# A change to a kernel

A Trainium2 kernel in raw Bass. Each change is traced through the code before it is run; then its result is given, and at the end why.

## The inputs

From the reference program:

~~~python
kernel_name = 'mk_conv_attn_hybrid_d4_conv_nchw512_r4_86b449'
~~~

The reference program's inputs, by name, type and shape:

~~~text
x: float32 [16, 128, 32, 32]
L0_conv_conv_w: float32 [128, 8, 3, 3]
L0_conv_bn1_gamma: float32 [128]
L0_conv_bn1_beta: float32 [128]
L0_conv_bn2_gamma: float32 [128]
L0_conv_bn2_beta: float32 [128]
L0_conv_prelu_a: float32 [128]
L1_conv_w_qkv: float32 [384, 128]
L1_conv_w_dw: float32 [384, 1, 5, 5]
L1_conv_w_pw: float32 [48, 8, 8]
L1_conv_w_proj: float32 [128, 256]
L1_conv_bn_gamma: float32 [128]
L1_conv_bn_beta: float32 [128]
L2_attn_wq_s: float32 [128, 128]
L2_attn_wk_s: float32 [128, 128]
L2_attn_wv_r: float32 [128, 32]
L2_attn_wq_r: float32 [128, 128]
L2_attn_wk_ret: float32 [16, 16]
L2_attn_w_out: float32 [128, 128]
L2_ffn_router_w: float32 [11, 128]
L2_ffn_W1: float32 [6, 128, 341]
L2_ffn_b1: float32 [6, 341]
L2_ffn_W2: float32 [6, 341, 128]
L2_ffn_b2: float32 [6, 128]
L3_attn_Wq: float32 [128, 4096]
L3_attn_bq: float32 [4096]
L3_attn_Wk: float32 [128, 1024]
L3_attn_bk: float32 [1024]
L3_attn_Wv: float32 [128, 1024]
L3_attn_bv: float32 [1024]
L3_attn_Wo: float32 [1024, 128]
L3_attn_bo: float32 [128]
L3_ffn_gate_w: float32 [1, 128, 8]
L3_ffn_experts: float32 [8, 128, 128]
~~~

## The kernel

This version passes the check below. Parts that the changes do not touch are left out, as marked.

~~~python
from contextlib import ExitStack
import concourse.bass as bass
from concourse import mybir
F32 = mybir.dt.float32
BF16 = mybir.dt.bfloat16
ALU = mybir.AluOpType
ACT = mybir.ActivationFunctionType
AX = mybir.AxisListType
C = 128
B = 16
HW = 32
N = HW * HW
T = B * N
CH = 512
# ... lines 15 to 17 left out
    def __init__(self, eng, sem, base=0):
        self.eng, self.sem, self.base, self.n = eng, sem, base, 0
# ... lines 20 to 23 left out
class Mem:
# ... lines 25 to 33 left out
    def sb(self, name, shape, dt=F32):
        return self.ctx.enter_context(self.nc.sbuf_tensor(f"{self.tag}_{name}", shape, dt))
    def ps(self, name, shape, dt=F32):
        return self.ctx.enter_context(self.nc.psum_tensor(f"{self.tag}_{name}", shape, dt))
    def sem(self, name):
        self.sems.append(self.nc.alloc_semaphore(f"{self.tag}_{name}"))
        return self.sems[-1]
# ... lines 41 to 44 left out
def block_mask(g, out, k):
    cols = out.shape[1]
    view = out.rearrange("p (b k) -> p b k", k=k)
# ... lines 48 to 54 left out
        s = m.sem("step")
# ... lines 56 to 73 left out
def phase_conv(nc, K, D, X):
    P = HW + 2
    TAPS = 9
    CIN = 8
    NW = CIN * TAPS
    with Mem(nc, "conv") as m:
        Y = m.sb("Y", [C, T])
# ... lines 81 to 92 left out
        acc = [m.ps(f"acc{u}", [C, CH]) for u in range(2)]
# ... lines 94 to 105 left out
        acc_ready, stat_done, acc_saved = m.sem("acc_ready"), m.sem("stat_done"), m.sem("acc_saved")
# ... lines 107 to 117 left out
        with nc.Block() as block:
# ... lines 119 to 169 left out
            def _(v):
# ... lines 171 to 228 left out
                with v.Fori(0, NCH // 2) as i:
                    for h in range(2):
                        v.wait_ge(acc_saved, 2 * i + h + 1 + 2)
                        v.bn_stats(stats[:, bass.ds(2 * i + h, 1), :],
                                   Y[:, bass.ds((2 * i + h) * CH, CH)]).then_inc(stat_done, 1)
# ... lines 234 to 260 left out
            def _(a):
# ... lines 262 to 265 left out
                a.sem_inc(acc_saved, 2)
                def signs(b, u):
                    a.activation(img[u][:, 1:HW + 1, 1:HW + 1],
                                 X[:, bass.ds(b * N, N)].rearrange("c (y x) -> c y x", x=HW), ACT.Sign,
                                 bias=sm[:, 9, bass.ds(b, 1)], scale=sm[:, 8, bass.ds(b, 1)]).then_inc(img_ready, 1)
                def save(b, h):
                    a.wait_ge(acc_ready, 2 * b + h + 1)
                    a.copy(Y[:, bass.ds(b * N + h * CH, CH)], acc[h][:, :]).then_inc(acc_saved, 1)
# ... lines 274 to 284 left out
                def affine(b):
                    yb = Y[:, bass.ds(b * N, N)]
                    a.activation(yb, yb, ACT.Identity, bias=sm[:, 10, bass.ds(b, 1)], scale=S2).then_inc(lin_ready, 1)
# ... lines 288 to 301 left out
                for b in (B - 2, B - 1):
                    a.wait_ge(res_ready, b - 1)
                    negative_part(b, b % 2)
# ... lines 305 to 316 stand in the diff
    import numpy as np
    w = w_dw.reshape(16, PARTS, HD, 5, 5).transpose(1, 0, 2, 3, 4).reshape(PARTS, 4, 32, 5, 5)
    w = w[1:]
    out = np.zeros((4, 32, 2, 4, NG), w.dtype)
    seen = set()
    for g, (gy, gx) in enumerate(PLACES):
        for t, (py, px) in enumerate(PATTERN):
            y, x = gy + py, gx + px
# ... lines 325 to 330 stand in the diff
    if not isinstance(value, int) or value > 0:
        eng.wait_ge(sem, value)
def over_batches(eng, batch):
    batch(0, 0, 0)
    batch(1, 1, 0)
    with eng.Fori(1, B // 2 - 1) as i:
        for u in range(2):
# ... lines 338 to 356 stand in the diff
        wqkv = m.sb("wqkv", [C, PARTS, C])
        wproj = m.sb("wproj", [C, 2, C])
        pwt = m.sb("pwt", [C, PARTS, 4, 32])
        dwt = m.sb("dwt", [C, 2, 4, NG])
        taps = m.sb("taps", [C, TAPS])
        wpq = m.sb("wpq", [C, C])
        dwq = m.sb("dwq", [C, N])
        mask32 = m.sb("mask32", [C, 32])
        wagg = m.sb("wagg", [C, 2, 4, NG, 32])
        densel = m.sb("densel", [C, 2, 32])
# ... lines 367 to 369 left out
        rep = m.sb("rep", [C, 2, 4, REP])
        agg = m.sb("agg", [C, 2, N])
        q_base = [m.sb(f"qb{u}", [C, N]) for u in range(2)]
        q_agg = m.sb("qa", [C, N])
        kT = m.sb("kT", [C, 9, C])
        vT = m.sb("vT", [C, 9, C + 2])
        num_w = [m.sb(f"nw{u}", [C, C]) for u in range(3)]
        den_w = [m.sb(f"dw{u}", [C, 32]) for u in range(3)]
        ksum = m.sb("ksum", [C, 1])
        rec = m.sb("rec", [C, CH])
        recs = [m.sb(f"recs{u}", [C, CH]) for u in range(2)]
# ... lines 381 to 392 stand in the diff
        acc_ready, acc_saved = m.sem("acc_ready"), m.sem("acc_saved")
        rep_in = {p: m.sem(f"rep_in{p}") for p in (1, 2)}
        tap_done = m.sem("tap_done")
        tp_ready, tp_saved = m.sem("tp_ready"), m.sem("tp_saved")
        vk_ready, vk_saved = m.sem("vk_ready"), m.sem("vk_saved")
        q_ready = m.sem("q_ready")
        den_ready, den_read, rec_ready = m.sem("den_ready"), m.sem("den_read"), m.sem("rec_ready")
        nb_ready, rb_ready, recs_ready, o_ready = (m.sem(x) for x in ("nb_ready", "rb_ready", "recs_ready", "o_ready"))
        y_mm, y_saved, y_stat = m.sem("y_mm"), m.sem("y_saved"), m.sem("y_stat")
        y_out = [m.sem("y_out0"), m.sem("y_out1")]
        def window(u, p, dy, dx, rows=HW):
            at = MARGIN + dy * SIDE + dx
            return pad[u][:, p, at:at + rows * SIDE].rearrange("c (y x) -> c y x", x=SIDE)[:, :, 0:HW]
        def interior(u, p, row, rows):
            return window(u, p, 2 + row, 2, rows)
# ... lines 408 to 412 left out
        def acc_aggregate(b, last):
            return 12 * b + (6 if last else 12)
        def tp_base(b):
            return 10 * b - 4 if not isinstance(b, int) or b else 0
        def tp_aggregate(b, last):
            return 10 * b + (6 if last else 12)
        def vk_base(b):
            return 2 * b - 1 if not isinstance(b, int) or b else 0
        def vk_aggregate(b, last):
            return 2 * b + (1 if last else 2)
        with nc.Block() as block:
            @block.sync
            def _(sp):
                sp.dma_start(wqkv[:, :, :], D["w_qkvT"]).then_inc(w_in, 16)
                sp.dma_start(wproj[:, :, :], D["w_projT"]).then_inc(w_in, 16)
# ... lines 428 to 430 left out
                def replicate(b, u):
                    for p in (1, 2):
                        sp.wait_ge(acc_saved, 12 * b + 2 * p if not isinstance(b, int) or b else 2 * p + 2)
                        for j in range(4):
                            for t in range(4):
                                sp.dma_start(rep[32 * t:32 * t + 32, p - 1, j, :],
                                             pad[u][32 * j:32 * j + 32, p, SHIFTS[t]:SHIFTS[t] + REP]).then_inc(rep_in[p], 16)
                over_batches(sp, lambda b, u, last: replicate(b, u))
            @block.gpsimd
            def _(g):
# ... lines 441 to 456 left out
                with g.Fori(0, B) as b:
                    for h in range(2):
                        g.wait_ge(y_saved, 2 * b + h + 1)
                        g.dma_start(D["proj"][:, bass.ds(b * N + h * CH, CH)], y[h][:, :]).then_inc(y_out[h], 16)
# ... lines 461 to 463 left out
            def _(pe):
                pe.wait_ge(w_in, 80)
                pe.wait_ge(wagg_ready, 1)
                pe.wait_ge(const_ready, 1)
                def project(b):
# ... lines 469 to 498 stand in the diff
                        c = step[2]
                        p, lo, hi = fills(9 if base else 8)[c]
                        n = tp_base(b) if base else tp_aggregate(b, last)
                        if c == 0:
                            pe.wait_ge(acc_saved, (acc_project(b) if base else acc_aggregate(b, last)) + 6)
# ... lines 504 to 508 left out
                        for r in range(lo, hi):
                            source = pad[u][:, p, ROW0 + r * C:ROW0 + (r + 1) * C] if base else agg[:, p - 1, r * C:(r + 1) * C]
                            done = pe.transpose(tp[c % 2][:, r - lo, :], source, K["ident"][:, :])
# ... lines 512 to 527 stand in the diff
                                at = 32 * (2 * h + z)
                                done = pe.matmul(dp[at:at + 32, :], w[:, :], q[:, h * CH:(h + 1) * CH], start=True, stop=True)
                        done.then_inc(den_ready, 1)
                    elif kind == "nr":
                        h = step[1]
                        pe.wait_ge(rec_ready, b + 1)
                        if h == 0:
                            pe.wait_ge(tp_saved, tp_aggregate(b, True) + 4 if last or isinstance(b, int) and b == B - 2
                                       else tp_base(b + 2) + 4)
# ... lines 537 to 539 left out
                        for z in range(2):
                            at = 32 * (2 * h + z)
                            done = pe.matmul(rb[z][:, :], spread[at:at + 32, :], rec[at:at + 32, :], start=True, stop=True)
                        done.then_inc(rb_ready, 1)
                        for z, (w, q) in enumerate(((num_w[u], q_base[u]), (num_w[2], q_agg))):
                            for r in range(4):
                                rows, out = slice(32 * r, 32 * r + 32), (r + z) % 4 * 32
                                done = pe.matmul(nb[z][out:out + 32, :], w[rows, rows], q[rows, h * CH:(h + 1) * CH],
                                                 start=True, stop=True)
                        done.then_inc(nb_ready, 1)
# ... lines 550 to 574 stand in the diff
                v.wait_ge(w_in, 80)
                step(v.reduce_sum(mask32[:, :], K["mask8"][:, :].rearrange("p (t c) -> p c t", t=4), AX.X))
                step(v.tensor_tensor(wpq[:, :], pwt[:, 0, :, :].rearrange("p j c -> p (j c)"), K["mask8"][:, :], ALU.mult))
# ... lines 578 to 580 left out
                for p in range(2):
                    step(v.tensor_tensor(wagg[:, p, :, :, :],
                                         pwt[:, p + 1, :, :].rearrange("p j (o c) -> p j o c", o=1).to_broadcast([C, 4, NG, 32]),
                                         dwt[:, p, :, :].rearrange("p j (g o) -> p j g o", o=1).to_broadcast([C, 4, NG, 32]),
                                         ALU.mult))
                v.sem_inc(wagg_ready, 1)
                step(v.memset(densel[:, :, :], 0.0))
                for s in range(2):
                    step(v.tensor_copy(densel[:, s, 16 * s:16 * s + 16], K["mask8"][:, 0:C:HD]))
                v.wait_ge(const_ready, 1)
                def work(step, b, u, last):
                    kind = step[0]
                    base = "base" in step
# ... lines 594 to 604 stand in the diff
                        v.wait_ge(den_read, b + 1)
                        v.reciprocal(rec[:, :], rec[:, :]).then_inc(rec_ready, 1)
                    elif kind == "nr":
                        h = step[1]
                        v.wait_ge(nb_ready, 2 * b + h + 1)
                        wait_if(v, y_mm, 2 * b + h)
                        for z in range(2):
                            v.wait_ge(recs_ready, 4 * b + 2 * h + z + 1)
                            v.tensor_tensor(o[z][:, :], nb[z][:, :], recs[z][:, :], ALU.mult).then_inc(o_ready, 1)
                def tap(b, u, t):
                    image = window(u, 0, *divmod(t, 5))
                    out = dwq[:, :].rearrange("c (y x) -> c y x", x=HW)
                    if t == 0:
                        wait_if(v, acc_ready, 12 * b + 6)
                        v.tensor_scalar(out, image, taps[:, 0:1], None, ALU.mult).then_inc(tap_done, 1)
                    else:
                        v.wait_ge(tap_done, TAPS * b + t)
                        v.scalar_tensor_tensor(out, image, taps[:, t:t + 1], out, ALU.mult, ALU.add).then_inc(tap_done, 1)
                def statistics(b):
                    for h in range(2):
                        v.wait_ge(y_saved, 2 * b + h + 1)
                        v.bn_stats(stats[:, bass.ds(2 * b + h, 1), :], y[h][:, :]).then_inc(y_stat, 1)
                for step in BASE_STEPS:
# ... lines 628 to 638 stand in the diff
                        statistics(b - 1)
                over_batches(v, batch)
                for step in OUTPUTS:
                    work(step, B - 1, 1, True)
                statistics(B - 1)
            @block.scalar
            def _(a):
                a.wait_ge(pad_zero, 2)
                def project(b, u):
                    n = acc_project(b)
                    for c in range(6):
                        p, h = divmod(c, 2)
                        if h == 0 and (not isinstance(b, int) or b >= 2):
                            if p == 0:
                                a.wait_ge(tap_done, TAPS * (b - 1))
                            else:
# ... lines 655 to 661 stand in the diff
                    cols = slice(h * CH, (h + 1) * CH)
                    if part == 2:
                        a.activation(q_agg[:, cols], acc[h][:, :], ACT.Relu).then_inc(acc_saved, 1)
# ... lines 665 to 671 stand in the diff
                        p, lo, hi = fills(9 if base else 8)[c]
                        n, k = (tp_base(b), vk_base(b)) if base else (tp_aggregate(b, last), vk_aggregate(b, last))
                        if c == 0:
                            wait_if(a, vk_ready, k)
                        a.wait_ge(tp_ready, n + c + 1)
                        if p == 1:
                            a.activation(kT[:, lo:hi, :], tp[c % 2][:, 0:hi - lo, :], ACT.Relu).then_inc(tp_saved, 1)
                        else:
                            a.copy(vT[:, lo:hi, 0:C], tp[c % 2][:, 0:hi - lo, :]).then_inc(tp_saved, 1)
                    elif step[0] == "nr":
                        h = step[1]
                        a.wait_ge(rb_ready, 2 * b + h + 1)
                        for z in range(2):
                            wait_if(a, o_ready, 4 * b + 2 * h + z - 1)
                            a.copy(recs[z][:, :], rb[z][:, :]).then_inc(recs_ready, 1)
                    elif step[0] == "y":
                        h = step[1]
# ... lines 689 to 695 stand in the diff
                def batch(b, u, last):
# ... lines 697 to 704 stand in the diff
                        chunk(b, c, last)
                over_batches(a, batch)
                for step in OUTPUTS:
                    work(step, B - 1, True)
def phase_linatt_norm(nc, K, D, X):
    with Mem(nc, "lan") as m:
        y = [m.sb(f"y{u}", [C, 2 * N]) for u in range(2)]
# ... lines 712 to 714 left out
        S, T0, V = (cv[:, i:i + 1] for i in range(3))
# ... lines 716 to 719 left out
        W = 2 * N
        NT = T // W
        with nc.Block() as block:
            @block.sync
            def _(sp):
                def load(k, u):
                    sp.dma_start(y[u][:, :], D["proj"][:, bass.ds(k * W, W)]).then_inc(y_in[u], 16)
# ... lines 727 to 763 left out
def over(eng, total, step, r=2, peel=1):
    for n in range(r * peel):
        step(n, n % r, False)
    with eng.Fori(peel, total // r - 1) as i:
        for u in range(r):
            step(r * i + u, u, False)
    for n in range(total - r, total):
        step(n, n % r, n == total - 1)
# ... lines 772 to 774 left out
    def __init__(self, m, K, X, r=2):
        self.K, self.X, self.r = K, X, r
# ... lines 777 to 844 left out
def phase_attn_prep(nc, K, D, X):
    R = 4
    with Mem(nc, "ap") as m:
# ... lines 848 to 853 left out
        part = [m.sb(f"part{w}", [C, 2, 3, CH], BF16) for w in range(R)]
# ... lines 855 to 865 left out
        with nc.Block() as block:
# ... lines 867 to 892 left out
                def step(n, w, last):
                    ln.gpsimd(g, n, w % 2)
                    if not isinstance(n, int) or n > 1:
                        lows(n - 2, (w - 2) % R)
# ... lines 897 to 900 left out
            def _(pe):
# ... lines 902 to 905 left out
                def step(n, u, last):
                    ln.tensor_back(pe, n, u)
                    if ahead(n):
                        ln.tensor_front(pe, n + 2, u)
                    pe.wait_ge(ln.saved, n + 1)
                    for z, w in enumerate((wq, wk)):
                        wait_if(pe, left1, 2 * n - 1 + z)
                        pe.matmul(pz[z][:, :], w[:, :], xc[u][:, :], start=True, stop=True).then_inc(z_ready, 1)
                    for h in range(2):
                        wait_if(pe, uv_saved, 2 * n - 1 + h)
                        for r in range(2):
                            k = 2 * h + r
                            done = pe.matmul(puv[h][:, r, :], xc[u][:, k * C:(k + 1) * C], wuv[:, :], start=True, stop=True)
                        done.then_inc(uv_ready, 1)
# ... lines 920 to 931 left out
                def step(n, w, last):
                    u = w % 2
                    wait_if(v, uv_ready, 2 * n - 2)
                    ln.vector_save(v, n, xc[u][:, :])
                    if not isinstance(n, int) or n > 0:
                        results(n - 1, (w - 1) % R)
                    if ahead(n):
                        ln.vector_stats(v, n + 2, u)
# ... lines 940 to 955 left out
                def step(n, w, last):
                    if not isinstance(n, int) or n > 0:
                        mids(n - 1, (w - 1) % R)
                    if not last:
                        ln.scalar(a, n + 1, (w + 1) % 2)
                    if ahead(n, 3):
                        ln.sync(a, n + 3, (w + 1) % 2)
                    for z in range(2):
                        a.wait_ge(z_ready, 2 * n + z + 1)
                        wait_if(a, z_out[w], 16 // R * (n - w))
                        a.activation(part[w][:, z, 0, :], pz[z][:, :], ACT.Copy, scale=SCALE if z == 0 else 1.0).then_inc(high, 1)
# ... lines 967 to 978 left out
SLOTS = 4
# ... lines 980 to 989 left out
def side_work(k, first, last):
    post = not first
    work = []
# ... lines 993 to 1012 left out
def phase_attn(nc, K, D, X):
# ... lines 1014 to 1018 left out
    with Mem(nc, "at") as m:
# ... lines 1020 to 1037 left out
        S = [m.ps(f"S{u}", [C, CH]) for u in range(RING)]
        num = m.ps("num", [C, CH])
        den = m.ps("den", [C, CH])
# ... lines 1041 to 1059 left out
        def side_at(b, what, last=False):
# ... lines 1061 to 1083 left out
        with nc.Block() as block:
            @block.sync
            def _(sp):
# ... lines 1087 to 1093 left out
                def rows(b, u, z):
# ... lines 1095 to 1132 left out
            def _(g):
# ... lines 1134 to 1140 left out
                def retrieve(b, h, part, tokens):
                    done = (0, 1, 4, 7, 7, 9, 10)[part]
# ... lines 1143 to 1231 left out
                def values(b, u, k):
                    g, j = divmod(k, 8)
                    if k == 0:
                        pe.wait_ge(rv_in[u], 8 * (b - u) + 16)
                    if j == 0:
                        wait_if(pe, num_saved, 4 * b + g)
                    pe.wait_ge(p_ready, HEADS * b + 4 * k + 4)
                    for i in range(QUAD):
                        last = pe.matmul(num[32 * i:32 * i + 32, :], rvt[u][:, j, :], P[k % SLOTS][:, i, :],
                                         start=(j == 0), stop=(j == 7))
                    last.then_inc(pv_done, 1)
# ... lines 1243 to 1391 left out
def phase_norm(nc, K, X, Y, tag, tokens=None):
    with Mem(nc, tag) as m:
        R = 4
# ... lines 1395 to 1405 left out
                def step(n, u, last):
                    if tokens is None:
                        ln.scalar(a, n, u)
                        return
                    wait_if(a, tok_out[u], 16 // R * (n - u))
                    ln.scalar(a, n, u)
                    a.wait_ge(ln.xt_ready, n + 1)
                    a.dma_start(tokens[bass.ds(n * CH, CH), :].rearrange("(r p) c -> p r c", p=C), ln.xt[u][:, :, :])\
                     .then_inc(tok_out[u], 16)
# ... lines 1415 to 1420 left out
                def step(n, u, last):
                    ln.tensor_back(pe, n, u)
                    if ahead(n, R):
                        ln.tensor_front(pe, n + R, u)
# ... lines 1425 to 1429 left out
                def step(n, u, last):
                    ln.vector_save(v, n, Y[:, bass.ds(n * CH, CH)])
                    if ahead(n, R):
                        ln.vector_stats(v, n + R, u)
# ... lines 1434 to 1439 left out
FT = 16
# ... lines 1441 to 1446 left out
        for j, part in enumerate(parts):
            w[i, j] = part / 6
    return w
def phase_router(nc, K, D, Y, wcol, b2w):
    with Mem(nc, "rt") as m:
# ... lines 1452 to 1465 left out
        px = m.ps("px", [C, FT, B])
# ... lines 1467 to 1471 left out
        NM, SUM, V1, V2, R1, S = (cv[:, i:i + 1] for i in range(6))
# ... lines 1473 to 1537 left out
def phase_ffn(nc, K, D, X, Y, wcol, b2w):
    R = 4
    LEAD = 2
    with Mem(nc, "ff") as m:
# ... lines 1542 to 1551 left out
        with nc.Block() as block:
# ... lines 1553 to 1558 left out
            def _(pe):
# ... lines 1560 to 1565 left out
                def batch(b, u, last):
                    pe.wait_ge(w2_ready, b + 1)
                    for j in range(ITEMS):
# ... lines 1569 to 1576 left out
                        done = pe.matmul(po[half][:, :], w2s[u][:, f, :], hs[j % R][:, :],
# ... lines 1578 to 1610 left out
def phase_gqa(nc, K, D, X, Y):
    GH = G8 * H4
    TL = N // C
    with Mem(nc, "gq") as m:
# ... lines 1615 to 1647 left out
        with nc.Block() as block:
# ... lines 1649 to 1654 left out
                def step(b, u, last):
                    wait_if(sp, s_mm, b - 1)
                    sp.dma_start(ys[u][:, :], Y[:, bass.ds(b * N, N)]).then_inc(y_in[u], 16)
                over(sp, B, step)
            @block.tensor
            def _(pe):
# ... lines 1661 to 1691 left out
                def step(b, u, last):
                    if not isinstance(b, int) or b + 2 < B:
                        scores(b + 2, u)
                    pe.wait_ge(a_ready, b + 1)
                    for h in range(2):
                        wait_if(pe, x_ready, 2 * b - 1 + h)
                        pe.matmul(po[h][:, :], A[u][:, :], Y[:, bass.ds(b * N + h * CH, CH)], start=True, stop=True).then_inc(o_mm, 1)
                    if not last:
                        sums(b + 1)
# ... lines 1701 to 1707 left out
            def _(v):
# ... lines 1709 to 1764 left out
                def step(b, u, last):
                    st = Chain(v, dstep, NW * b + FIRST)
                    if not last:
                        below_max(b + 1, st)
                    mixing(b, u, st)
                    if not last:
                        weights(b + 1, st)
                        assert st.n == NW
                    for h in range(2):
                        v.wait_ge(o_mm, 2 * b + h + 1)
                        xb = X[:, bass.ds(b * N + h * CH, CH)]
                        v.scalar_tensor_tensor(xb, po[h][:, :], bias[u][:, :], xb, ALU.add, ALU.add).then_inc(x_ready, 1)
                over(v, B, step)
E8 = 8
ITERS = 8
# ... lines 1780 to 1786 stand in the diff
        G = m.sb("G", [C, NT, E8])
        tmp = m.sb("tmp", [C, NT, E8])
        cg = m.sb("cg", [C, NT, E8])
        mask = m.sb("mask", [C, NT, E8], BF16)
        oneb = m.sb("oneb", [C, C], BF16)
        lower = m.sb("lower", [C, C], BF16)
        uu = m.sb("uu", [C, NT])
        ss = m.sb("ss", [C, NT])
        vv = m.sb("vv", [C, E8])
        part = m.sb("part", [C, E8])
# ... lines 1797 to 1805 left out
        before = m.sb("before", [C, E8, NT])
# ... lines 1807 to 1810 left out
        rows = m.sb("rows", [C, E8, 2, C])
        tile_of, base, rank, tok = (m.sb(x, [C, E8]) for x in ("tile_of", "base", "rank", "tok"))
# ... lines 1813 to 1835 left out
        with nc.Block() as block:
            @block.sync
            def _(sp):
                sp.wait_ge(const_ready, 1)
                for j in range(4):
# ... lines 1841 to 1847 stand in the diff
            def _(g):
                step = Chain(g, pool)
                step(g.memset(gw[:, :, :], 0.0))
# ... lines 1851 to 1861 left out
            def _(pe):
                pe.wait_ge(g_in, 64)
                pe.wait_ge(const_ready, 2)
                def step(n, u, last):
                    wait_if(pe, g_copied, n - 1)
                    for j in range(4):
                        done = pe.matmul(pp[u][:, :, :].rearrange("p t e -> p (t e)"), gw[:, j, :],
                                         Y[:, bass.ds((4 * n + j) * CH, CH)], start=(j == 0), stop=(j == 3))
                    done.then_inc(g_mm, 1)
                    if not isinstance(n, int) or n:
                        tokens(n - 1, 1 - u)
                def tokens(n, u):
                    pe.wait_ge(g_copied, n + 1)
                    wait_if(pe, g_saved, n - 1)
                    for k in range(4):
                        done = pe.transpose(pq[u][:, :, :].rearrange("p t e -> p (t e)")[:, k * C:(k + 1) * C],
                                            gT[u][:, k * C:(k + 1) * C], K["ident"][:, :])
                    done.then_inc(g_tp, 1)
                over(pe, NG4, step, 2, 2)
                tokens(NG4 - 1, 1)
                for i in range(ITERS):
                    pe.wait_ge(v_ready, i + 1)
                    pe.matmul(pr[:, :], K["ones"][:, :], part[:, :], start=True, stop=True).then_inc(pe_s, 1)
# ... lines 1885 to 1900 left out
                for e in range(E8):
                    h, at = e // 4, slice((e % 4) * C, (e % 4 + 1) * C)
# ... lines 1903 to 1911 left out
            def _(a):
                def step(n, u, last):
                    a.wait_ge(g_mm, n + 1)
                    wait_if(a, g_tp, n - 1)
                    a.copy(gT[u][:, :], pp[u][:, :, :].rearrange("p t e -> p (t e)")).then_inc(g_copied, 1)
                over(a, NG4, step)
            @block.vector
            def _(v):
# ... lines 1920 to 2001 left out
                for h in range(2):
                    four = slice(4 * h, 4 * h + 4)
                    for dst, bank in ((onehotT[:, four, :], pp), (rows[:, four, 0, :], pq), (rows[:, four, 1, :], pw)):
# ... lines 2005 to 2007 left out
                pair = [flat(found[k]).rearrange("p (e z n) -> p e z n", z=2, n=C) for k in range(4)]
                for k in range(4):
# ... lines 2010 to 2034 stand in the diff
            @block.gpsimd
            def _(g):
                for e in range(E8):
                    g.indirect_dma_start(got[:, e, :], None, D["tokens"], bass.IndirectOffsetOnAxis(ap=ids[:, e:e + 1], axis=0))\
                     .then_inc(got_in, 16)
                for e in range(E8):
# ... lines 2041 to 2057 stand in the diff
                    pe.wait_ge(got_in, 16 * E8)
                    wait_if(pe, t_saved, e - 1)
                    pe.transpose(pt[e % 2][:, :], got[:, e, :], K["ident"][:, :]).then_inc(t_ready, 1)
                pe.wait_ge(e_in, 16)
                for e in range(E8):
                    pe.wait_ge(t_saved, e + 1)
# ... lines 2064 to 2076 stand in the diff
                    v.wait_ge(t_ready, e + 1)
                    v.tensor_copy(gotT[:, e, :], pt[e % 2][:, :]).then_inc(t_saved, 1)
                for e in range(E8):
                    v.wait_ge(o_mm, e + 1)
                    v.tensor_scalar(give[:, e, :], po[e % 2][:, :], ws[:, e:e + 1], None, ALU.mult).then_inc(o_saved, 1)
                def step(b, u, last):
                    for h in range(2):
                        v.wait_ge(x_mm, 2 * b + h + 1)
                        xb = X[:, bass.ds(b * N + h * CH, CH)]
                        v.tensor_tensor(xb, xb, px[u][h][:, :, :].rearrange("p r c -> p (r c)"), ALU.add).then_inc(x_ready, 1)
                over(v, B, step)
            @block.scalar
            def _(a):
                def step(b, u, last):
                    a.wait_ge(x_ready, 2 * b + 2)
                    a.dma_start(D["out"][bass.ds(b, 1)].rearrange("o c n -> c (o n)"), X[:, bass.ds(b * N, N)]).then_inc(out[u], 16)
# ... lines 2093 to 2095 left out
def build(nc, D):
    with ExitStack() as ctx:
        def sb(name, shape, dt=F32):
            return ctx.enter_context(nc.sbuf_tensor(name, shape, dt))
        K = {"ident": sb("ident", [C, C]), "ones": sb("ones", [C, C]),
             "neghalf": sb("neghalf", [C, C]), "mask8": sb("mask8", [C, C]),
             "eps": sb("eps", [C, 4]), "negone": sb("negone", [C, 4]),
             "stats": sb("bnstats", [C, NCH, 6])}
        X = sb("X", [C, T])
# ... lines 2105 to 2107 left out
        D["res"] = nc.dram_tensor("res", [T, C], F32).ap()
# ... lines 2109 to 2115 left out
        with Mem(nc, "ffn") as m:
            Y = m.sb("Y", [C, T])
            wcol, b2w = m.sb("wcol", [C, FT, B]), m.sb("b2w", [C, B])
            phase_norm(nc, K, X, Y, "n2")
            phase_router(nc, K, D, Y, wcol, b2w)
            phase_ffn(nc, K, D, X, Y, wcol, b2w)
        with Mem(nc, "gqa") as m:
            Y = m.sb("Y", [C, T])
            phase_norm(nc, K, X, Y, "n3")
# ... lines 2125 to 2134 stand in the diff
    w = x["L0_conv_conv_w"]
    out = {"x": x["x"].reshape(B, C, N),
           "conv_w": w.reshape(C, 72),
# ... lines 2138 to 2142 left out
    out["w_projT"] = np.stack([w[:, 0], np.roll(w[:, 1], 32, axis=0)], axis=1)
# ... lines 2144 to 2176 left out
    arrays, D = {}, {}
    for name, a in data.items():
        arrays[f"in_{name}_dram"] = a
        D[name] = nc.dram_tensor(f"in_{name}_dram", a.shape, mybir.dt.from_np(a.dtype), kind="ExternalInput").ap()
# ... lines 2181 to 2184 left out
~~~

## The check

Each version is built for the chip and then run in the instruction-level simulator with its race detector on. The run must end, and the outputs must be finite and agree with the reference within bounds. A version can fail by a data race, a semaphore race, a deadlock, NaN or inf, wrong values, a read of memory that it has not written, or a refusal by the build. The simulator fills memory that was never written with NaN and refuses most reads of bytes that still belong to an earlier tile. The race detector takes semaphore waits and drains, with what follows from them, as order. Queue order serves between TensorE's matmuls and transposes, except in the row-tile case below; on another engine it does not order a compute instruction's write after an earlier compute instruction's read, whatever the distance. It also counts as data races, when nothing orders them, two engines on one PSUM bank and 32-partition quadrant, reads included; two matmuls from different row tiles of one tiling mode into one bank and quadrant; and two Pool instructions in which different Q7 cores both read or both write the same 16 partitions, the cores being counted from each operand's start partition. A wait on an engine's compute instruction covers its earlier compute instructions. Most reads of SBUF or PSUM bytes last written under another tensor's name are refused, padding included.

## Change 1, to the kernel above

~~~diff
--- before.py
+++ after.py
@@ -305,12 +305,16 @@
 HD = 8
 PARTS = 3
 SIDE = 36
-PATTERN = ((0, 0), (0, 1), (0, 3), (1, 3))
-PLACES = ((0, 1), (0, 0), (1, -1), (1, 1), (2, 0), (3, -1), (3, 1), (4, 0))
-NG = len(PLACES)
+PATTERN = ((0, 0), (0, 1), (0, 2), (0, 3))
+PLACES = tuple((y, 0) for y in range(5))
+SINGLES = tuple((y, 4) for y in range(5))
+NF = len(PLACES)
+NG = NF + len(SINGLES)
+TAP_SLOTS = 4 * NF + len(SINGLES)
+FIRST_SINGLE = 2 * NF
 SHIFTS = tuple(SIDE * y + x for y, x in PATTERN)
 MARGIN = 1
-REP = SIDE * SIDE + 2
+REP = SIDE * SIDE + 6
 PAD = MARGIN + REP + max(SHIFTS) + 2
 EPS_ATT = 1e-15
 def tap_weights(w_dw):
@@ -325,6 +329,9 @@
             if 0 <= y < 5 and 0 <= x < 5 and (y, x) not in seen:
                 seen.add((y, x))
                 out[t, :, :, :, g] = w[:, :, :, y, x].transpose(2, 0, 1)
+    for s, (y, x) in enumerate(SINGLES):
+        seen.add((y, x))
+        out[:, :, :, :, NF + s] = w[:, :, :, y, x].transpose(2, 0, 1)
     assert len(seen) == 25
     return out.reshape(C, 2, 4, NG)
 def wait_if(eng, sem, value):
@@ -338,19 +345,18 @@
             batch(2 * i + u, u, 0)
     batch(B - 2, 0, 0)
     batch(B - 1, 1, 1)
-SLOT = {0: [("tp", "agg", 0), ("tp", "agg", 1)], 2: [("tp", "agg", 2), ("tp", "agg", 3)], 5: [("vk", "agg")],
-        8: [("den",), ("tp", "base", 0), ("tp", "base", 1)], 10: [("tp", "base", 2), ("tp", "base", 3)],
-        14: [("nr", 0)], 18: [("y", 0), ("nr", 1)], 22: [("y", 1), ("tp", "base", 4), ("tp", "base", 5)],
-        26: [("vk", "base")]}
+SLOT = {0: [("tp", "agg", 0), ("tp", "agg", 1)], 2: [("tp", "agg", 2), ("tp", "agg", 3)], 4: [("vk", "agg")],
+        6: [("den",), ("tp", "base", 0), ("tp", "base", 1)], 8: [("tp", "base", 2), ("tp", "base", 3)],
+        12: [("nr", 0)], 17: [("y", 0), ("nr", 1)], 21: [("y", 1), ("tp", "base", 4), ("tp", "base", 5)],
+        23: [("vk", "base")]}
 BASE_STEPS = [s for g in sorted(SLOT) for s in SLOT[g] if "base" in s]
 OUTPUTS = [s for g in sorted(SLOT) for s in SLOT[g] if "base" not in s]
 TAPS = 25
-EARLY = 4
-BUSY = (5, 6, 8, 9, 10, 11, 14, 15, 18, 26, 27)
-TAP_AFTER = [g for g in range(4 * NG) if g not in BUSY]
-assert EARLY + len(TAP_AFTER) == TAPS
+TAPS_AT = {4: 12, 6: 1, 12: 5, 17: 6, 21: 1}
+DRAIN_AT = {FIRST_SINGLE + len(SINGLES) - 1: (0, 1), TAP_SLOTS - NF - 1: (2,), TAP_SLOTS - 1: (3,)}
+assert sum(TAPS_AT.values()) == TAPS
 def slot_work(first, last):
-    for g in range(4 * NG):
+    for g in range(TAP_SLOTS):
         yield g, [s for s in SLOT.get(g, ()) if not (last if "base" in s else first)]
 def phase_linatt(nc, K, D, X):
     with Mem(nc, "la") as m:
@@ -381,12 +387,12 @@
         o = [m.sb(f"o{u}", [C, CH]) for u in range(2)]
         y = [m.sb(f"y{u}", [C, CH]) for u in range(2)]
         stats = K["stats"]
-        acc = [m.ps(f"acc{u}", [C, CH]) for u in range(2)]
+        acc = [m.ps(f"acc{u}", [C, CH]) for u in range(4)]
         rb = [m.ps(f"rb{u}", [C, CH]) for u in range(2)]
         tp = [bank[:, :].rearrange("p (r c) -> p r c", c=C) for bank in rb]
-        vkp = m.ps("vkp", [C, CH])
         nb = [m.ps(f"nb{u}", [C, CH]) for u in range(2)]
-        dp = m.ps("dp", [C, CH])
+        vkp = {"agg": acc[3], "base": acc[1]}
+        dp, yp = acc[2], acc[0]
         w_in = m.sem("w_in")
         pool, vec = m.sem("pool"), m.sem("vec")
         const_ready, pad_zero, wagg_ready = m.sem("const_ready"), m.sem("pad_zero"), m.sem("wagg_ready")
@@ -469,30 +475,60 @@
                     n = acc_project(b)
                     for c in range(6):
                         p, h = divmod(c, 2)
-                        wait_if(pe, acc_saved, n + c - 1)
-                        pe.matmul(acc[h][:, :], wqkv[:, p, :], X[:, bass.ds(b * N + h * CH, CH)],
+                        wait_if(pe, acc_saved, n + c - 3)
+                        if c == 3 and isinstance(b, int) and b == 1:
+                            pe.wait_ge(vk_saved, 1)
+                        pe.matmul(acc[(c + 2) % 4][:, :], wqkv[:, p, :], X[:, bass.ds(b * N + h * CH, CH)],
                                   start=True, stop=True).then_inc(acc_ready, 1)
-                def group(b, n, i):
-                    c, g = divmod(i, NG)
+                def view(rows, p, h, j, gy, gx):
+                    at = MARGIN + (gy + 16 * h) * SIDE + gx
+                    return rep[rows, p - 1, j, at:at + 16 * SIDE].rearrange("c (y x) -> c y x", x=SIDE)[:, :, 0:HW]
+                def four_taps(b, n, c, g, last):
                     p, h = c // 2 + 1, c % 2
-                    if g == 0:
-                        pe.wait_ge(rep_in[p], 256 * b + 256)
-                        wait_if(pe, acc_saved, n + c - 1)
-                    gy, gx = PLACES[g]
-                    at = MARGIN + (gy + 16 * h) * SIDE + gx
+                    if g == 0 and c < 2:
+                        if h == 0:
+                            pe.wait_ge(rep_in[1], 256 * b + 256)
+                        wait_if(pe, acc_saved, n if last else n + c - 3)
+                    if g == NF - 1 and c == 1:
+                        pe.wait_ge(rep_in[2], 256 * b + 256)
+                        wait_if(pe, acc_saved, n)
+                        if not isinstance(b, int) or b:
+                            pe.wait_ge(den_read, b)
+                            pe.wait_ge(vk_saved, vk_aggregate(b - 1, False) + 1)
                     for j in range(4):
-                        view = rep[:, p - 1, j, at:at + 16 * SIDE].rearrange("c (y x) -> c y x", x=SIDE)
-                        last = pe.matmul(acc[h][32 * j:32 * j + 32, :], wagg[:, p - 1, j, g, :],
-                                         view[:, :, 0:HW], start=(g == 0), stop=(g == NG - 1))
-                    if g == NG - 1:
-                        last.then_inc(acc_ready, 1)
-                def queries(b, n):
+                        done = pe.matmul(acc[c][32 * j:32 * j + 32, :], wagg[:, p - 1, j, g, :],
+                                         view(slice(0, C), p, h, j, *PLACES[g]),
+                                         start=(c < 2 and g == 0), stop=(c >= 2 and g == NF - 1))
+                    if c >= 2 and g == NF - 1:
+                        done.then_inc(acc_ready, 1)
+                def one_tap(s):
+                    y, x = SINGLES[s]
+                    for c in (2, 3, 0, 1):
+                        p, h = c // 2 + 1, c % 2
+                        rows = slice(32 * c, 32 * c + 32)
+                        for j in range(4):
+                            done = pe.matmul(acc[c][32 * j:32 * j + 32, :], wagg[rows, p - 1, j, NF + s, :],
+                                             view(rows, p, h, j, y - PATTERN[c][0], x - PATTERN[c][1]),
+                                             start=(c >= 2 and s == 0), stop=(c < 2 and s == len(SINGLES) - 1))
+                        if c < 2 and s == len(SINGLES) - 1:
+                            done.then_inc(acc_ready, 1)
+                def taps_at(b, n, i, last):
+                    if i < FIRST_SINGLE:
+                        four_taps(b, n, *divmod(i, NF), last)
+                    elif i < FIRST_SINGLE + len(SINGLES):
+                        one_tap(i - FIRST_SINGLE)
+                    else:
+                        four_taps(b, n, *divmod(i - len(SINGLES), NF), last)
+                def queries(b, n, last):
                     pe.wait_ge(tap_done, TAPS * b + TAPS)
+                    wait_if(pe, y_saved, 2 * b)
                     for h in range(2):
-                        wait_if(pe, acc_saved, n + 4 + h - 1)
+                        pe.wait_ge(acc_saved, n + 1 + h)
+                        if h == 1 and not last:
+                            pe.wait_ge(vk_saved, vk_base(b + 1) + 1)
                         pe.matmul(acc[h][:, :], wpq[:, :], dwq[:, h * CH:(h + 1) * CH], start=True, stop=True)\
                           .then_inc(acc_ready, 1)
-                def work(step, b, u, last):
+                def work(step, b, u, last, n_acc):
                     kind = step[0]
                     base = "base" in step
                     if kind == "tp":
@@ -512,16 +548,16 @@
                         done.then_inc(tp_ready, 1)
                     elif kind == "vk":
                         tiles = 9 if base else 8
-                        n, k = (tp_base(b), vk_base(b)) if base else (tp_aggregate(b, last), vk_aggregate(b, last))
+                        n = tp_base(b) if base else tp_aggregate(b, last)
+                        pe.wait_ge(acc_saved, n_acc + 2 if base else n_acc)
                         pe.wait_ge(tp_saved, n + len(fills(tiles)))
-                        wait_if(pe, vk_saved, k)
                         for r in range(tiles):
-                            done = pe.matmul(vkp[:, 0:C + 1], kT[:, r, :], vT[:, r, 0:C + 1],
+                            done = pe.matmul(vkp[step[1]][:, 0:C + 1], kT[:, r, :], vT[:, r, 0:C + 1],
                                              start=(r == 0), stop=(r == tiles - 1))
                         done.then_inc(vk_ready, 1)
                     elif kind == "den":
                         pe.wait_ge(vk_saved, vk_aggregate(b, last) + 1)
-                        wait_if(pe, y_saved, 2 * b)
+                        pe.wait_ge(acc_saved, n_acc)
                         pe.wait_ge(q_ready, b + 1)
                         for h in range(2):
                             for z, (w, q) in enumerate(((den_w[u], q_base[u]), (den_w[2], q_agg))):
@@ -550,25 +586,26 @@
                     else:
                         h = step[1]
                         pe.wait_ge(o_ready, 4 * b + 2 * h + 2)
+                        pe.wait_ge(acc_saved, n_acc + 1)
                         if h == 1:
                             pe.wait_ge(y_saved, 2 * b + 1)
-                        pe.matmul(dp[:, :], wproj[:, 0, :], o[0][:, :], start=True, stop=False)
-                        pe.matmul(dp[:, :], wproj[:, 1, :], o[1][:, :], start=False, stop=True).then_inc(y_mm, 1)
+                        pe.matmul(yp[:, :], wproj[:, 0, :], o[0][:, :], start=True, stop=False)
+                        pe.matmul(yp[:, :], wproj[:, 1, :], o[1][:, :], start=False, stop=True).then_inc(y_mm, 1)
                 project(0)
                 for step in BASE_STEPS:
-                    work(step, 0, 0, False)
+                    work(step, 0, 0, False, 4)
                 def batch(b, u, last):
                     if not last:
                         project(b + 1)
                     n = acc_aggregate(b, last)
                     for i, steps in slot_work(isinstance(b, int) and b == 0, last):
-                        group(b, n, i)
+                        taps_at(b, n, i, last)
                         for step in steps:
-                            work(step, b + 1 if "base" in step else b - 1, 1 - u, False)
-                    queries(b, n)
+                            work(step, b + 1 if "base" in step else b - 1, 1 - u, False, n)
+                    queries(b, n, last)
                 over_batches(pe, batch)
                 for step in OUTPUTS:
-                    work(step, B - 1, 1, True)
+                    work(step, B - 1, 1, True, acc_aggregate(B - 1, True) + 4)
             @block.vector
             def _(v):
                 step = Chain(v, vec)
@@ -594,11 +631,12 @@
                     if kind == "vk":
                         w, s = (u, 0) if base else (2, 1)
                         v.wait_ge(vk_ready, (vk_base(b) if base else vk_aggregate(b, last)) + 1)
+                        v.tensor_tensor(num_w[w][:, :], vkp[step[1]][:, 0:C], K["mask8"][:, :], ALU.mult)
+                        v.tensor_scalar(den_w[w][:, :], densel[:, s, :], vkp[step[1]][:, C:C + 1], None, ALU.mult)\
+                         .then_inc(vk_saved, 1)
                         if base:
                             v.tensor_scalar(q_base[u][:, :].rearrange("c (y x) -> c y x", x=HW), interior(u, 0, 0, HW),
                                             0.0, None, ALU.max).then_inc(q_ready, 1)
-                        v.tensor_tensor(num_w[w][:, :], vkp[:, 0:C], K["mask8"][:, :], ALU.mult)
-                        v.tensor_scalar(den_w[w][:, :], densel[:, s, :], vkp[:, C:C + 1], None, ALU.mult).then_inc(vk_saved, 1)
                     elif kind == "den":
                         v.wait_ge(den_ready, b + 1)
                         v.tensor_scalar(rec[:, :], dp[:, :], EPS_ATT, None, ALU.add).then_inc(den_read, 1)
@@ -628,11 +666,11 @@
                     work(step, 0, 0, False)
                 def batch(b, u, last):
                     first = isinstance(b, int) and b == 0
-                    for t in range(EARLY):
-                        tap(b, u, t)
+                    t = 0
                     for i, steps in slot_work(first, last):
-                        if i in TAP_AFTER:
-                            tap(b, u, EARLY + TAP_AFTER.index(i))
+                        for t in range(t, t + TAPS_AT.get(i, 0)):
+                            tap(b, u, t)
+                        t += i in TAPS_AT
                         for step in steps:
                             work(step, b + 1 if "base" in step else b - 1, 1 - u, False)
                     if not first:
@@ -655,7 +693,7 @@
                                 a.wait_ge(rep_in[p], 256 * (b - 1))
                                 a.wait_ge(tp_ready, tp_base(b - 2) + 3 * p)
                         a.wait_ge(acc_ready, n + c + 1)
-                        a.copy(interior(u, p, 16 * h, 16), acc[h][:, :].rearrange("c (y x) -> c y x", x=HW)).then_inc(acc_saved, 1)
+                        a.copy(interior(u, p, 16 * h, 16), acc[(c + 2) % 4][:, :].rearrange("c (y x) -> c y x", x=HW)).then_inc(acc_saved, 1)
                 def chunk(b, c, last):
                     a.wait_ge(acc_ready, acc_aggregate(b, last) + c + 1)
                     part, h = c // 2, c % 2
@@ -665,7 +703,7 @@
                     else:
                         if h == 0:
                             wait_if(a, tp_ready, tp_aggregate(b - 1, False) + 2 * part + 2 if not isinstance(b, int) or b else 0)
-                        a.copy(agg[:, part, cols], acc[h][:, :]).then_inc(acc_saved, 1)
+                        a.copy(agg[:, part, cols], acc[c][:, :]).then_inc(acc_saved, 1)
                 def work(step, b, last):
                     if step[0] == "tp":
                         base, c = "base" in step, step[2]
@@ -689,7 +727,7 @@
                         a.wait_ge(y_mm, 2 * b + h + 1)
                         wait_if(a, y_stat, 2 * b + h - 1)
                         wait_if(a, y_out[h], 16 * b)
-                        a.copy(y[h][:, :], dp[:, :]).then_inc(y_saved, 1)
+                        a.copy(y[h][:, :], yp[:, :]).then_inc(y_saved, 1)
                 project(0, 0)
                 for step in BASE_STEPS:
                     work(step, 0, False)
@@ -697,8 +735,8 @@
                     if not last:
                         project(b + 1, 1 - u)
                     for i, steps in slot_work(isinstance(b, int) and b == 0, last):
-                        if i % NG == NG - 1:
-                            chunk(b, i // NG, last)
+                        for c in DRAIN_AT.get(i, ()):
+                            chunk(b, c, last)
                         for step in steps:
                             work(step, b + 1 if "base" in step else b - 1, False)
                     for c in (4, 5):
@@ -1780,7 +1818,7 @@
 TOP = N // E8
 NT = T // C
 CLIP = 1e-10
-def phase_route(nc, K, D, Y, ids, ws):
+def phase_route(nc, K, D, Y, ids, places, ws):
     with Mem(nc, "sk") as m:
         gw = m.sb("gw", [C, 4, C])
         gT = [m.sb(f"gT{u}", [C, CH]) for u in range(2)]
@@ -1841,7 +1879,7 @@
                     sp.dma_start(gw[:, j, 32 * j:32 * j + E8], D["gate_w"]).then_inc(g_in, 16)
                 sp.wait_ge(const_ready, 2)
                 for k in range(NT // 16):
-                    sp.dma_start(D["res"][k * 16 * C:(k + 1) * 16 * C, :].rearrange("(t p) c -> p t c", p=C),
+                    sp.dma_start(D["res"].rearrange("(p t) c -> p t c", p=C)[:, 16 * k:16 * k + 16, :],
                                  zeros[:, :, :]).then_inc(zero_out, 16)
                 sp.wait_ge(zero_out, 16 * (NT // 16))
             @block.gpsimd
@@ -2010,25 +2048,26 @@
                     step(v.tensor_tensor(sel[:, 2 * k:2 * k + 2, :], pair[k][:, :, 0, :], bc_n(rank[:, 2 * k:2 * k + 2]), ALU.is_le))
                 step(v.reduce_sum(tok[:, :], sel[:, :, :], AX.X))
                 step(v.scalar_tensor_tensor(ids[:, :], tile_of[:, :], float(C), tok[:, :], ALU.mult, ALU.add))
+                step(v.scalar_tensor_tensor(places[:, :], tok[:, :], float(NT), tile_of[:, :], ALU.mult, ALU.add))
                 step(v.tensor_tensor(sel[:, :, :], token[:, :].rearrange("p (o n) -> p o n", o=1).to_broadcast([C, E8, C]),
                                      bc_n(tok[:, :]), ALU.is_equal))
                 for k in range(4):
                     step(v.tensor_tensor(sel[:, 2 * k:2 * k + 2, :], sel[:, 2 * k:2 * k + 2, :], pair[k][:, :, 1, :], ALU.mult))
                 step(v.reduce_sum(ws[:, :], sel[:, :, :], AX.X))
-def phase_experts(nc, K, D, X, ids, ws):
+def phase_experts(nc, K, D, X, ids, places, ws):
     TI = N // C
     with Mem(nc, "ex") as m:
         ew = m.sb("ew", [C, E8, C])
         got = m.sb("got", [C, E8, C])
         gotT = m.sb("gotT", [C, E8, C])
         give = m.sb("give", [C, E8, C])
-        rows = [m.sb(f"rows{u}", [C, TI, C]) for u in range(2)]
+        rows = [m.sb(f"rows{u}", [C, TI, C]) for u in range(4)]
         pt = [m.ps(f"pt{u}", [C, C]) for u in range(2)]
         po = [m.ps(f"po{u}", [C, C]) for u in range(2)]
         px = [[m.ps(f"px{u}{h}", [C, 4, C]) for h in range(2)] for u in range(2)]
         e_in, got_in = m.sem("e_in"), m.sem("got_in")
         t_ready, t_saved, o_mm, o_saved, added = (m.sem(x) for x in ("t_ready", "t_saved", "o_mm", "o_saved", "added"))
-        rows_in = [m.sem("rows_in0"), m.sem("rows_in1")]
+        rows_in = [m.sem(f"rows_in{u}") for u in range(4)]
         out = [m.sem("out0"), m.sem("out1")]
         x_mm, x_ready = m.sem("x_mm"), m.sem("x_ready")
         with nc.Block() as block:
@@ -2041,17 +2080,17 @@
                     g.wait_ge(o_saved, e + 1)
                     if e:
                         g.wait_ge(added, 16 * e)
-                    g.indirect_dma_start(D["res"], bass.IndirectOffsetOnAxis(ap=ids[:, e:e + 1], axis=0), give[:, e, :], None,
+                    g.indirect_dma_start(D["res"], bass.IndirectOffsetOnAxis(ap=places[:, e:e + 1], axis=0), give[:, e, :], None,
                                          compute_op=ALU.add).then_inc(added, 16)
             @block.sync
             def _(sp):
                 sp.dma_start(ew[:, :, :], D["experts"]).then_inc(e_in, 16)
                 sp.wait_ge(added, 16 * E8)
                 def step(b, u, last):
-                    wait_if(sp, x_mm, 2 * b - 2)
-                    sp.dma_start(rows[u][:, :, :], D["res"][bass.ds(b * N, N), :].rearrange("(t p) c -> p t c", p=C))\
+                    wait_if(sp, x_mm, 2 * b - 6)
+                    sp.dma_start(rows[u][:, :, :], D["res"].rearrange("(p t) c -> p t c", p=C)[:, bass.ds(b * TI, TI), :])\
                       .then_inc(rows_in[u], 16)
-                over(sp, B, step)
+                over(sp, B, step, 4)
             @block.tensor
             def _(pe):
                 for e in range(E8):
@@ -2064,13 +2103,13 @@
                     wait_if(pe, o_saved, e - 1)
                     pe.matmul(po[e % 2][:, :], gotT[:, e, :], ew[:, e, :], start=True, stop=True).then_inc(o_mm, 1)
                 def step(b, u, last):
-                    pe.wait_ge(rows_in[u], 8 * (b - u) + 16)
+                    pe.wait_ge(rows_in[u], 4 * (b - u) + 16)
                     for h in range(2):
                         wait_if(pe, x_ready, 2 * b + h - 3)
                         for r in range(4):
-                            done = pe.transpose(px[u][h][:, r, :], rows[u][:, 4 * h + r, :], K["ident"][:, :])
+                            done = pe.transpose(px[u % 2][h][:, r, :], rows[u][:, 4 * h + r, :], K["ident"][:, :])
                         done.then_inc(x_mm, 1)
-                over(pe, B, step)
+                over(pe, B, step, 4)
             @block.vector
             def _(v):
                 for e in range(E8):
@@ -2125,10 +2164,11 @@
             phase_gqa(nc, K, D, X, Y)
         with Mem(nc, "moe") as m:
             Y = m.sb("Y", [C, T])
-            ids, ws = m.sb("ids", [C, E8], mybir.dt.int32), m.sb("ws", [C, E8])
+            ids, places = (m.sb(x, [C, E8], mybir.dt.int32) for x in ("ids", "places"))
+            ws = m.sb("ws", [C, E8])
             phase_norm(nc, K, X, Y, "n4", D["tokens"])
-            phase_route(nc, K, D, Y, ids, ws)
-            phase_experts(nc, K, D, X, ids, ws)
+            phase_route(nc, K, D, Y, ids, places, ws)
+            phase_experts(nc, K, D, X, ids, places, ws)
 def layout(inputs):
     import numpy as np
     x = {k: np.asarray(v) for k, v in inputs.items()}
~~~

### Trace

1. The hunks, in order.
 - Constants: `PATTERN` becomes four x-neighbours, `PLACES` 5 rows, `SINGLES` 5 taps. NF=5, NG=10, TAP_SLOTS=25, FIRST_SINGLE=10, REP=1302, PAD=1308.
 - `tap_weights`: five more columns of `dwt`.
 - `SLOT`, `TAPS_AT` and `DRAIN_AT`: a new schedule.
 - PSUM: `acc` becomes four banks. `vkp`, `dp` and `yp` become aliases of acc[3]/acc[1], acc[2] and acc[0].
 - PE: `project`, `four_taps`, `one_tap`, `queries`, and the waits in `vk`, `den` and `y`.
 - Vector: `vk` order, tap loop. Scalar: bank indices and drains.
 - Route and experts: `places`, the layout of `D["res"]`, four `rows` buffers.

2. Tap arithmetic. PLACES × PATTERN gives (y, 0..3), 20 taps. SINGLES adds (y, 4), so `len(seen) == 25` holds. `out[:, :, :, :, NF + s]` is (4,32,2,4) and takes a (32,2,4) value by broadcast, so every 32-row group carries the single weight. In `one_tap` bank c reads only rows 32c..32c+31, whose copy is shifted by c, at gx=4-c. The total is x=4, counted once. The sum is right.

3. Bounds. The largest four-tap view starts at 1+20·36=721 and ends at 1297. The largest single view (c=1) starts at 724 and ends at 1300, within 1302. The `rep` DMA reads pad up to 3+1302=1305 of 1308. The vector window (4,4) ends at 149+1152=1301. All fit. The pad memset stands in left-out lines.

4. Space. PSUM is 4+2+2=8 banks, as 2+2+1+2+1 was. SBUF per partition: X 65536 and K 2848; wqkv to densel 19748 (wagg 10240 of it); pad, taken as 2·3·1308·4=31392; rep 41664; agg, qb, qa 20480; kT and vT 9288; num_w, den_w, ksum 1924; rec, recs, o, y 14336. The sum is 207216 against about 212992. Growth is 2048+64+128-768=1472. `spread` is perhaps 512 more, and lines 367 to 369 are left out. It fits on what is printed.

5. Slots. i=0..4 is c=0, 5..9 is c=1, 10..14 is the singles for all four banks, 15..19 is c=2, 20..24 is c=3. Increments of `acc_ready` come at 14 (c=0, then c=1), 19 and 24. The scalar drains are (0,1), 2, 3 at the same slots. The counts n+1..n+4 keep their order.

6. `project` waits. The printed totals imply acc_project(b)=12b-6 for b≥1 and 0 for b=0. Bank (c+2)%4 gives c=0 acc[2], last saved as chunk 2 at n-3, and the wait is n-3. For c=1 it is n-2, for c=2 chunk 4 at n-1, for c=3 chunk 5 at n, and for c=4,5 n+1 and n+2. All match. Does project(1) differ, with n=6 and c=0 waiting for only 3 while project(0) c=4 is saved at 5? The preceding base `vk` runs `pe.wait_ge(acc_saved, n_acc + 2)` with n_acc=4, that is 6. Its acc[1] result is covered by `pe.wait_ge(vk_saved, 1)`.

7. Aggregate banks, b=0, n=12. c=0 waits 9, the save of project(1) c=2. c=1 waits 10. At i=9 it waits 12 for acc[2] and acc[3]. For b=15, n=186 is the last save of batch 14, and `n if last` asks for it. At i=9, `den_read` ≥ b covers the vector read of `dp`, and `vk_saved` ≥ 2b+1 covers the agg `vkp` (b=1: saves base 0, base 1, agg 0 make 3).

8. Aliases while taps are open. Agg vk uses acc[3] at slot 4 and den uses acc[2] at slot 6, both before slot 10 and both after `acc_saved` ≥ n. y uses acc[0] at 17 and 21 after n+1. Base vk uses acc[1] at 23 after n+2. So no `start=True` clears an open group. `queries` waits n+1, `y_saved` 2b, then n+2 and vk_base(b+1)+1 (b=0: 2). The final outputs use n_acc=agg+4: chunks 2 and 3 are saved, and y asks for chunk 4. Two engines in one bank are always separated.

9. Flags. For c<2 the first four-tap matmul starts each quadrant j and single 4 stops it. For c≥2 single 0 starts. The Trainium skill's PSUM page has the clear act on bank × quadrant, and each j owns one quadrant, so partial sums survive.

10. Do different row tiles collide? Singles at c=0..3 use row tiles 0..3, each with its own bank, and successive s repeat the same pair. Into acc[1], 128-row matmuls precede 32-row matmuls at rows 32..63. These are different tiling modes and share rows 32..63. The named conflict needs different row tiles of one mode. The Trainium skill's TensorE page also says matmuls start and end in program order. This mixed pair is a residual risk, but no stated rule condemns it.

11. `rep` reuse. Replication p=1 for b+1 waits 12(b+1)+2=n+2. After slot 14 no view reads p=1, since c=2,3 use p=2. For p=2 the wait is n+4, after slot 24. `rep_in[2]` is awaited at i=9, before single 0 first reads p=2.

12. Vector order. The taps go t=0..11 at 4, 12 at 6, 13..17 at 12, 18..23 at 17, 24 at 21, so 25 in all. The dwq overwrite waits `acc_ready` 12b+6, the previous queries. `q_base` is now written after the vk reads. Its last old readers are nr(b-2), awaited through `nb_ready`, and den still waits on `q_ready` and `vk_saved`.

13. Cycle search. PE at 9 needs vector slots 4 and 6, which need only PE slots 4 and 6. PE y0 at 17 needs the vector outputs of slot 12 and scalar chunk 0 at 14, behind scalar nr0 at 12, which needs PE nr0 at 12. Vector nr1 needs y_mm from y0, issued before nr1. PE slot 4 needs the scalar project copies, which wait on the previous batch's taps and replication. The relative order of steps in `SLOT` is unchanged, so the `tp`/`rb` sharing keeps its waits. No cycle.

14. Removed `wait_if(pe, vk_saved, k)`: its job was the single `vkp` bank. Steps 7 and 8 supply replacements. kT and vT are still guarded by `wait_if(a, vk_ready, k)`.

15. Route. Token tile·128+tok is placed at row tok·128+tile, exactly `places`. Zeroing covers t=0..127 in eight pieces, and the load takes t=8b..8b+7. `places` is int32, written by the same form of instruction as `ids`, before the next block. Scatter rows stay unique because the mapping is one to one, and successive scatters still wait on `added`.

16. Experts. `over(..., 4)` visits 0..3, 4..11, 12..15. rows[u] for b=4 waits x_mm 2, the reads of b=0. `rows_in[0]` at b=4 waits 32, at b=12 64. px[u%2][h] waits x_ready 2b+h-3, the add of b-2. The 8192 added bytes sit in a phase of about 167 KB.

17. Nothing found breaks a wait, a bound or a value. The riskiest new access is the singles' `start=True` into acc[2] and acc[3], which den and vk have just used. `pe.wait_ge(den_read, b)` and the `vk_saved` wait at g == NF-1 close it. The forecast is a pass, with the mixed row-tile accumulation and the unseen pad lines as the remaining doubt.

Verdict before the run: it passes the check (chance of passing: 82 in 100).

### Result

The version passed the check. It also gave the right result on a Trainium2 chip.

## Why change 1 passed

A near version failed with a data race:

~~~text
PsumBankConflict: PSUM bank conflict (core 0): DVE READ(la_acc1) and the earlier PE WRITE(la_acc1) both use PSUM bank 1, partitions 0-31, and nothing orders them: the earlier instruction is PE instruction #327 and engine DVE is only synchronized with PE instructions through #323.
Prior Instruction I-1099 :  PE Matmult wait:S[la_acc_saved]>=6 out=[dt.float32@la_acc1_set:[[512, 128], [1, 512]]] in=[dt.float32@X_set+1536:[[16384, 128], [1, 512]], dt.float32@la_wqkv_set+128:[[384, 128], [1, 128]]] start_tensor_calc=True stop_tensor_calc=True tile_size=(128, 128) tile_position=(0, 0)  update:S[la_acc_ready]++1
[cut]
~~~

From that version to this one:

~~~diff
--- before.py
+++ after.py
@@ -311,5 +311,5 @@
 NF = len(PLACES)
 NG = NF + len(SINGLES)
-SLOTS = 4 * NF + len(SINGLES)
+TAP_SLOTS = 4 * NF + len(SINGLES)
 FIRST_SINGLE = 2 * NF
 SHIFTS = tuple(SIDE * y + x for y, x in PATTERN)
@@ -354,8 +354,8 @@
 TAPS = 25
 TAPS_AT = {4: 12, 6: 1, 12: 5, 17: 6, 21: 1}
-DRAIN_AT = {FIRST_SINGLE + len(SINGLES) - 1: (0, 1), SLOTS - NF - 1: (2,), SLOTS - 1: (3,)}
+DRAIN_AT = {FIRST_SINGLE + len(SINGLES) - 1: (0, 1), TAP_SLOTS - NF - 1: (2,), TAP_SLOTS - 1: (3,)}
 assert sum(TAPS_AT.values()) == TAPS
 def slot_work(first, last):
-    for g in range(SLOTS):
+    for g in range(TAP_SLOTS):
         yield g, [s for s in SLOT.get(g, ()) if not (last if "base" in s else first)]
 def phase_linatt(nc, K, D, X):
@@ -477,4 +477,6 @@
                         p, h = divmod(c, 2)
                         wait_if(pe, acc_saved, n + c - 3)
+                        if c == 3 and isinstance(b, int) and b == 1:
+                            pe.wait_ge(vk_saved, 1)
                         pe.matmul(acc[(c + 2) % 4][:, :], wqkv[:, p, :], X[:, bass.ds(b * N + h * CH, CH)],
                                   start=True, stop=True).then_inc(acc_ready, 1)
~~~

The place that could most easily break is the first reuse of acc[1] after it has served as the base `vkp` bank. The opening `BASE_STEPS` leave batch 0's vk product in acc[1], and the Vector engine reads it twice before `vk_saved` reaches 1. Then `project(1)` with c=3 writes `acc[(3 + 2) % 4]`, the same bank. Its wait, `acc_saved` ≥ 6+3-3 = 6, covers only scalar copies. The added `if c == 3 and isinstance(b, int) and b == 1: pe.wait_ge(vk_saved, 1)` covers the Vector reads.

The near version lacked those two lines. It also differed in a name: its `SLOTS` is bound again to 4 by the later module line `SLOTS = 4`, so `slot_work` would have walked only four slots when called. `TAP_SLOTS` mends that separate fault, which plays no part in this race, since `project(1)` comes before the slots. The message names this matmul: X offset 1536 = 1024+512, `wqkv` offset 128 (p=1), wait `acc_saved` ≥ 6. DVE was synchronized only through PE #323, likely the last vk matmul, and #327 is the fourth after it, c=3.

Later projections need no such wait, because `queries` for h == 1 already holds PE on `vk_base(b + 1) + 1` before it writes acc[1]. Batch 0's base product has no `queries` before `project(1)`.

The deciding rule comes from the message and the Trainium skill's PSUM page: two engines must not use one bank and quadrant at once. A chip run of the near version was not run; this version was right on a chip.

The trace in hindsight. The forecast was right. Step 6 decided it: it found that `acc_saved` does not cover the vk product in acc[1] and closed it with `pe.wait_ge(vk_saved, 1)`, the line the near version lacked. Step 8 supplies the `queries` wait that protects later batches. Recounted: 12 + 1 + 5 + 6 + 1 = 25 taps, views ending at 1297 and 1300 of 1302, 207216 bytes, growth 1472. Step 4 rested on unseen tensors and pad lines, and step 6 inferred `acc_project` from the counts. The pass settles those, and the chip run bears out the mixed row-tile accumulation left open in step 10. Step 17 named acc[2] and acc[3] as riskiest, while the near version failed on acc[1].

To carry over. When one PSUM bank is given several roles, check every write to it against the last reader on each engine, the first trip included: a count kept by ScalarE copies says nothing about VectorE reads that no wait of ScalarE covers, and the wait that covers later trips may not yet have run before the first.
